# A change to a kernel

A Trainium2 kernel in raw Bass. Each change is traced through the code before it is run; then its result is given, and at the end why.

## The inputs

From the reference program:

~~~python
kernel_name = 'mk_metaformer_d1_conv_nhwc512_r4_fe1062'
_drawn_inputs = setup_inputs
def setup_inputs(seed: int=0):
    np.random.seed(seed)
    _w = jnp.asarray
    def _rec_inputs():
        import jax
        import jax.numpy as jnp
        _gk = jax.random.key(seed)
        x = -0.000125 + 0.9999 * jax.random.normal(jax.random.fold_in(_gk, 1), (16, 16, 16, 128), jnp.float32)
        return x
    x = _rec_inputs()
    def _L0_conv_setup():
        import jax, jax.numpy as jnp
        import numpy as np
        B, H, W, C = (16, 16, 16, 128)
        DIM, VDIM = (64, 64)
        key = jax.random.key(seed)
        ks = jax.random.split(key, 5)
        s = 0.02
        return {'x': jax.random.normal(ks[0], (B, H, W, C), jnp.float32), 'Wq': jax.random.normal(ks[1], (C, DIM), jnp.float32) * s, 'bq': jnp.zeros((DIM,), jnp.float32), 'Wk': jax.random.normal(ks[2], (C, VDIM), jnp.float32) * s, 'bk': jnp.zeros((VDIM,), jnp.float32), 'Wv': jax.random.normal(ks[3], (C, VDIM), jnp.float32) * s, 'bv': jnp.zeros((VDIM,), jnp.float32), 'Wr': jax.random.normal(ks[4], (DIM, C), jnp.float32) * s, 'br': jnp.zeros((C,), jnp.float32)}
    _L0_conv_all = _L0_conv_setup()
    _L0_conv_in = {k: v for k, v in _L0_conv_all.items() if k in ('Wq', 'bq', 'Wk', 'bk', 'Wv', 'bv', 'Wr', 'br')}
    del _L0_conv_all
    def _L0_ffn_setup():
        import jax, jax.numpy as jnp
        import numpy as np
        NUM_EXPERTS = 8
        TOP_K = 2
        key = jax.random.key(seed)
        ks = jax.random.split(key, 6)
        B, S, D, F, E = (2, 512, 128, 384, NUM_EXPERTS)
        scale = 0.02
        return {'x': jax.random.normal(ks[0], (B, S, D), dtype=jnp.float32), 'Wg': jax.random.normal(ks[1], (D, E), dtype=jnp.float32) * scale, 'W1': jax.random.normal(ks[2], (E, D, F), dtype=jnp.float32) * scale, 'W2': jax.random.normal(ks[3], (E, F, D), dtype=jnp.float32) * scale, 'W3': jax.random.normal(ks[4], (E, D, F), dtype=jnp.float32) * scale, 'b3': jax.random.normal(ks[5], (E, F), dtype=jnp.float32) * scale}
    _L0_ffn_all = _L0_ffn_setup()
    _L0_ffn_in = {k: v for k, v in _L0_ffn_all.items() if k in ('Wg', 'W1', 'W2', 'W3', 'b3')}
    del _L0_ffn_all
    return {'x': x, 'L0_conv_Wq': _L0_conv_in['Wq'], 'L0_conv_bq': _L0_conv_in['bq'], 'L0_conv_Wk': _L0_conv_in['Wk'], 'L0_conv_bk': _L0_conv_in['bk'], 'L0_conv_Wv': _L0_conv_in['Wv'], 'L0_conv_bv': _L0_conv_in['bv'], 'L0_conv_Wr': _L0_conv_in['Wr'], 'L0_conv_br': _L0_conv_in['br'], 'L0_ffn_Wg': _L0_ffn_in['Wg'], 'L0_ffn_W1': _L0_ffn_in['W1'], 'L0_ffn_W2': _L0_ffn_in['W2'], 'L0_ffn_W3': _L0_ffn_in['W3'], 'L0_ffn_b3': _L0_ffn_in['b3']}
def setup_inputs(seed=0):
    import zlib
    import numpy as np
    out = dict(_drawn_inputs(seed))
    spreads = {'L0_conv_bq': (0.0, 0.8),
     'L0_conv_bk': (0.0, 0.8),
     'L0_conv_bv': (0.0, 0.8),
     'L0_conv_br': (0.0, 0.1)}
    factors = {'L0_conv_Wq': 8.0,
     'L0_conv_Wk': 8.0,
     'L0_conv_Wv': 8.0,
     'L0_conv_Wr': 8.0,
     'L0_ffn_Wg': 8.0,
     'L0_ffn_W1': 7.884,
     'L0_ffn_W2': 7.832,
     'L0_ffn_W3': 7.863,
     'L0_ffn_b3': 8.0}
    for name, (base, spread) in spreads.items():
        noise = np.random.default_rng([zlib.crc32(name.encode()), seed]).standard_normal(out[name].shape)
        drawn = base * np.exp(spread * noise) if base else spread * noise
        out[name] = jnp.asarray(drawn.astype(out[name].dtype))
    for name, factor in factors.items():
        out[name] = (out[name] * factor).astype(out[name].dtype)
    return out
~~~

## The kernel

This version passes the check below. Parts that the changes do not touch are left out, as marked.

~~~python
from contextlib import ExitStack
import concourse.bass as bass
from concourse import mybir
F32 = mybir.dt.float32
F32R = mybir.dt.float32r
BF16 = mybir.dt.bfloat16
I32 = mybir.dt.int32
U32 = mybir.dt.uint32
ALU = mybir.AluOpType
ACT = mybir.ActivationFunctionType
AX = mybir.AxisListType
P = 128
LN_C_EPS = 1e-6
LN_T_EPS = 1e-5
def ds(start, size):
    return slice(start, start + size) if isinstance(start, int) else bass.ds(start, size)
class Step:
    def __init__(self, pair, offset):
        self.pair, self.offset = pair, offset
        self.par = offset % 2
        self.half = pair + offset // 2
        self.n = pair * 2 + offset
    def shift(self, k):
        return Step(self.pair, self.offset + k)
class Slot:
    def __init__(self, n, ring, tiles):
        self.n, self.size, self.tiles = n, ring, tiles
        self.par = n % 2
        self.ring = n % ring
        self.round = n // ring
    def shift(self, k):
        return Slot(self.n + k, self.size, self.tiles)
    def has(self, k):
        return 0 <= self.n + k < self.tiles
def build(nc, x, Wq, bq, Wk, bk, Wv, bv, Wr, br, Wg, W1, W2, W3, b3, out):
    B, H, W, C = x.shape
    TOK = B * H * W
    NT = TOK // P
    DIM = Wq.shape[1]
    VDIM = Wk.shape[1]
    E, _, F = W1.shape
    TPU = 4
    NU = NT // TPU
    IMG = H * W
    K = 2
    KF = F // P
    CE = C + E
    REGION = TOK + P
    NS = (K * TOK + E * (P - 1)) // P
    SPARE = NS - K * TOK // P
    LOADED_FIRST = 3
    TURNS = {4: {k: k - 2 for k in range(1, 8)},
# ... lines 53 to 56 left out
    FIRST_STEP = 4
    FINAL = 38
    PHASES = ((2, 0, 16), (4, 16, 32), (6, 32, 48), (7, 48, NS))
    PADS_BEHIND = 47
    MOST = max(end - first for _, first, end in PHASES)
    ROW = P + 2
    RING = 16
    RESULTS = 8
    LAST_RING = 4
    DEST, WEIGHT = P, P + 1
# ... lines 67 to 71 left out
    sorted_rows = nc.dram_tensor("sorted_rows", [E * REGION + SPARE * P, ROW], F32)
    result_rows = nc.dram_tensor("result_rows", [K * TOK + (E + SPARE) * P, P], F32)
    with ExitStack() as ctx:
        def sb(name, shape, dt=F32):
            return ctx.enter_context(nc.sbuf_tensor(name, shape, dt))
        def sem(name):
            return ctx.enter_context(nc.semaphore(name))
        bank = [ctx.enter_context(nc.psum_tensor(f"bank{i}", [P, 512], F32)) for i in range(8)]
        ident = sb("ident", [P, P])
        earlier = sb("earlier", [P, P], BF16)
        all_ones = sb("all_ones", [P, P], BF16)
        iota_e = sb("iota_e", [P, E])
        iota_ei = sb("iota_ei", [P, E], I32)
        region_i = sb("region_i", [P, E], I32)
        region = sb("region", [P, E])
        dest_ids = sb("dest_ids", [P, NT, K], I32)
        slot_ids = sb("slot_ids", [1, NS])
        slot_ids_i = sb("slot_ids_i", [1, NS], I32)
        up_to = sb("up_to", [1, E, E])
        b3_in8 = sb("b3_in8", [E, F])
        b3_hi = sb("b3_hi", [E, F], F32R)
        b3_lo = sb("b3_lo", [E, F], F32R)
        b3_parts = sb("b3_parts", [2, E, F], F32R)
        eps = sb("eps", [P, 2, TPU])
        pad_rows = sb("pad_rows", [P, E + SPARE, ROW])
        wkv = sb("wkv", [P, P])
        bkv = sb("bkv", [P, 1])
        wq = sb("wq", [P, DIM])
        bq_col = sb("bq_col", [DIM, 1])
        wr = sb("wr", [DIM, CE])
        br_row = sb("br_row", [2, CE])
        br_hi = sb("br_hi", [2, CE], F32R)
        br_lo = sb("br_lo", [2, CE], F32R)
        br_first = sb("br_first", [2, CE])
        br_parts = sb("br_parts", [2, CE], F32R)
        ones_row = sb("ones_row", [2, P], F32R)
        wq_t = sb("wq_t", [DIM, C])
        wqr = sb("wqr", [P, CE])
        bq_wide = sb("bq_wide", [DIM, P])
        bqr = sb("bqr", [P, CE])
        wg = sb("wg", [P, E])
        wg_mid = sb("wg_mid", [P, E])
        w_down = sb("w_down", [P, E, F])
        w_up = sb("w_up", [P, E, 2, 2, F], F32R)
        x_all = sb("x_all", [P, NT, C])
        x1_all = x_all
        stats = sb("stats", [P, 2, TPU, 6])
        mean_var = sb("mean_var", [P, 2, TPU, 2])
        var_eps = sb("var_eps", [P, 2, TPU])
        log_var = sb("log_var", [P, 2, TPU])
        rough = sb("rough", [P, 2, TPU])
        newton = [sb(f"newton{i}", [P, 2, TPU]) for i in range(2)]
        rstd = sb("rstd", [P, 2, TPU])
        shift = sb("shift", [P, 2, TPU])
# ... lines 126 to 134 left out
        xk = sb("xk", [P, 2 * VDIM])
        mix = sb("mix", [P, 2 * CE])
        row_buf = [sb(f"row_buf{i}", [P, TPU, K, ROW]) for i in range(2)]
        std_x = [sb(f"std_x{i}", [P, TPU]) for i in range(2)]
# ... lines 139 to 182 left out
        UC = TPU * C
# ... lines 184 to 189 left out
        pool_consts = sem("pool_consts")
        dve_consts = sem("dve_consts")
        kv_in = sem("kv_in")
        small_in = sem("small_in")
# ... lines 194 to 257 left out
        pool_steps = sem("pool_steps")
# ... lines 259 to 285 left out
        POOL_CONSTS = 8
        RANK = 2 * CE
        COUNTS = 2 * CE
        EXPERT_LOADS = 16 * 2
        SCATTERS = K * TPU
        block = ctx.enter_context(nc.Block())
        def at_least(eng, semaphore, value):
            if not (isinstance(value, int) and value <= 0):
                eng.wait_ge(semaphore, value)
        def wait_in_front(eng, own, *waits):
            for semaphore, value in waits:
                eng.wait_ge(semaphore, value)
            eng.sem_inc(own, 1)
        def exists(u):
            return 0 <= u.n < NU
        def has_norms(m):
            return 0 <= m.n < NU + 3
        def mean_var_read(n):
            return [] if isinstance(n, int) and n <= 0 else [(shift_ready, n)]
        def wait_norms(eng, m):
            if exists(m.shift(-1)):
                eng.wait_ge(xn_ready, m.n)
            else:
                at_least(eng, tn_ready, m.n - 3)
        def run_units(iteration):
            for i in range(-3, NU + 1):
                iteration(Step(0, i))
        def slot_of_turn(i, k):
            n = TURNS.get(i.n, {}).get(k)
            return None if n is None else Slot(n, RING, NS)
        def late(s):
            return s.n >= FINAL
        def spare(s):
            return late(s) and (s.n - FINAL) % 2 == 1
        def h_of(s):
            return bank[0 if spare(s) else 5][:, 0:F]
        def g_of(s):
            return bank[1 if spare(s) else 6][:, 0:F]
        def act_t_of(s):
            return bank[2 if spare(s) else 7][:, 0:F]
        def rows_t_of(s):
            return bank[3][:, 0:P] if s.n > FINAL else bank[5][:, F:F + P]
        def experts_of_step(i):
            return {-1: (0,), 0: (1, 2), 1: (3, 4), 2: (5, 6, 7)}.get(i.n, ())
        def wait_scattered(eng, u):
            if u.n >= 0:
                eng.wait_ge(scattered[u.par], 16 * SCATTERS * (u.half + 1))
        def pad_region(eng, e):
            n_rows = eng.value_load(count_i[0:1, e:e + 1], min_val=0, max_val=TOK)
            eng.dma_start(sorted_rows[ds(n_rows + e * REGION, P), :], pad_rows[:, e, :]).then_inc(pads_in, 16)
        @block.sync
        def _(sp):
            def load_x(u):
                at_least(sp, x_in[u.par], u.half * 16)
                sp.dma_start(x_all[:, ds(u.n * TPU, TPU), :].rearrange("p (b s) c -> p b (s c)", s=2),
                             x_tok[:, ds(u.n * 2, 2), :]).then_inc(x_in[u.par], 16)
            load_x(Step(0, 0))
            for dst, src in ((wkv[:, 0:VDIM], Wk), (wkv[:, VDIM:P], Wv),
                             (bkv[0:VDIM, :], bk.unsqueeze(1)), (bkv[VDIM:P, :], bv.unsqueeze(1))):
                sp.dma_start(dst, src).then_inc(kv_in, 16)
            for u in range(1, 4):
                load_x(Step(0, u))
            def load_experts_of(first, last, done):
                sp.dma_start(w_raw[:, first:last, 0, :], W1[first:last].rearrange("e c f -> c e f")).then_inc(done, 16)
                sp.dma_start(w_raw[:, first:last, 1, :], W3[first:last].rearrange("e c f -> c e f")).then_inc(done, 16)
            sp.dma_start(b3_in8[:], b3).then_inc(b3_in, 16)
            load_experts_of(0, LOADED_FIRST, early_in)
            for u in range(4, NU):
                load_x(Step(0, u))
            load_experts_of(LOADED_FIRST, E, late_in)
            for k in range(KF):
                sp.dma_start(w_down[:, :, k * C:(k + 1) * C],
                             W2[:, k * P:(k + 1) * P, :].rearrange("e p d -> p e d")).then_inc(down_in, 16)
            sp.wait_ge(pool_consts, POOL_CONSTS)
            for i in range(SPARE):
                first = E * REGION + i * P
                sp.dma_start(sorted_rows[first:first + P, :], pad_rows[:, E + i, :]).then_inc(pads_in, 16)
            for part, done, half in ((b3_hi, b3_hi_ready, 0), (b3_lo, b3_lo_ready, 1)):
                sp.wait_ge(done, 1)
                for e in range(E):
                    sp.dma_start(b3_parts[:].bitcast(F32)[half:half + 1, e, :], part[:].bitcast(F32)[e:e + 1, :]).then_inc(b3_ready, 16)
            def load_rows(s):
                for p, (unit, first, _) in enumerate(PHASES):
                    if s.n == first:
                        if p == len(PHASES) - 1:
                            sp.wait_ge(pads_in, 16 * (E + SPARE))
                        sp.wait_ge(table_ready, p + 1)
                        wait_scattered(sp, Step(0, unit - 1))
                        wait_scattered(sp, Step(0, unit))
                at_least(sp, y_out[s.ring], s.round * 16)
                row = sp.value_load(slot_row[0:1, s.n:s.n + 1], min_val=0, max_val=E * REGION + (SPARE - 1) * P)
                sp.dma_start(xs[s.ring][:], sorted_rows[ds(row, P), :]).then_inc(xs_in[s.ring], 16)
            for n in range(NS):
                load_rows(Slot(n, RING, NS))
                if n == PADS_BEHIND:
                    sp.wait_ge(count_ready, 1)
                    for e in range(E):
                        pad_region(sp, e)
            def load_results(u, k):
                at_least(sp, y_in[u.ring][k], u.round * 16)
                src = result_rows[ds(u.n * TPU * P + k * TOK, TPU * P), :]
                sp.dma_start(both[:, ds((u.n * K + k) * UC, UC)].rearrange("p (b m) -> p b m", b=2),
                             src.rearrange("(b p s) c -> p b (s c)", p=P, s=2)).then_inc(y_in[u.ring][k], 16)
            def load_half(k):
                for u in range(NU):
                    load_results(Slot(u, LAST_RING, NU), k)
            sp.wait_ge(half_table, 1)
            for b in range(RING):
                count = sp.value_load(first_half[0:1, b:b + 1], min_val=16, max_val=16 * ((NS + RING - 1) // RING))
                wait_in_front(sp, waited_sp, (y_out[b], count))
            load_half(0)
            for b in range(RING):
                sp.wait_ge(y_out[b], 16 * ((NS - b + RING - 1) // RING))
            load_half(1)
        @block.tensor
        def _(pe):
            def transpose_wq():
                pe.wait_ge(proj_in, 16 * 3)
                nc.tensor.transpose(bank[7][0:DIM, 0:P], wq[:], ident[:]).then_inc(wq_t_ps, 1)
            def weights_product():
                pe.wait_ge(wq_t_sb, 1)
                pe.wait_ge(wr_logits_sb, 2)
                nc.tensor.matmul(bank[3][:, 0:CE], wq_t[:], wr[:], start=True, stop=True).then_inc(wqr_ps, 1)
                pe.wait_ge(bq_wide_ready, 1)
                nc.tensor.matmul(bank[3][:, CE:2 * CE], bq_wide[:], wr[:], start=True, stop=True).then_inc(wqr_ps, 1)
            def transpose_wr():
                nc.tensor.transpose(bank[3][0:C, 0:DIM], wr[:, 0:C], ident[0:DIM, 0:DIM]).then_inc(wr_t_ps, 1)
            def mean_of_wg():
                pe.wait_ge(small_in, 16 * 3)
                nc.tensor.matmul(bank[6][:, 0:E], mean_of, wg[:], start=True, stop=True).then_inc(wg_mean_ps, 1)
            def logits_of_weights():
                pe.wait_ge(wg_mid_ready, 1)
                pe.wait_ge(wr_t_sb, 1)
                nc.tensor.matmul(bank[3][0:DIM, 2 * CE:2 * CE + E], wr_t, wg_mid[:],
                                 start=True, stop=True).then_inc(wr_logits_ps, 1)
                pe.wait_ge(br_wide_ready, 1)
                nc.tensor.matmul(bank[3][:, 2 * CE + E:2 * CE + 2 * E], br_wide, wg_mid[:],
                                 start=True, stop=True).then_inc(wr_logits_ps, 1)
            def transpose_xn(u):
                pe.wait_ge(xn_ready, u.n + 1)
                at_least(pe, exp_done, u.n)
                for t in range(TPU):
                    last = nc.tensor.transpose(bank[0][:, t * P:(t + 1) * P], xn[u.par][:, t, :], ident[:])
                last.then_inc(xnt_ps, 1)
            def project_kv(u):
                pe.wait_ge(xnt_sb, u.n + 1)
                nc.tensor.matmul(bank[0][:], wkv[:], xn_t[:], start=True, stop=True).then_inc(kv_ps, 1)
            def transpose_probs(u):
                pe.wait_ge(probs_ready, u.n + 1)
                at_least(pe, mix_sb, u.n)
                at_least(pe, count_read, sum(unit + 1 < u.n for unit, _, _ in PHASES))
                for t in range(TPU):
                    last = nc.tensor.transpose(bank[1][:, t * VDIM:(t + 1) * VDIM],
                                               probs[u.par][0:VDIM, t // 2, (t % 2) * P:(t % 2 + 1) * P],
                                               ident[0:VDIM, 0:VDIM])
                last.then_inc(pk_ps, 1)
            def weigh_tokens(u):
                pe.wait_ge(pk_sb, u.n + 1)
                for m in range(2):
                    for s in range(2):
                        last = nc.tensor.matmul(bank[1][:, 3 * P + m * VDIM:3 * P + (m + 1) * VDIM],
                                                xn[u.par][:, 2 * m + s, :],
                                                pk[:, 2 * m + s, :], start=(s == 0), stop=(s == 1))
                last.then_inc(xk_ps, 1)
            def mix_channels(u):
                pe.wait_ge(xk_sb, u.n + 1)
                at_least(pe, wqr_sb, 2)
                for m in range(2):
                    last = nc.tensor.matmul(bank[1][VDIM:P, m * CE:(m + 1) * CE],
                                            xk[:, m * VDIM:(m + 1) * VDIM], wqr[:], start=True, stop=True)
                last.then_inc(mix_ps, 1)
            def spread_br(u):
                at_least(pe, x1_ready, u.n)
                at_least(pe, x_logits_sb, min(u.n + 2, NU))
                at_least(pe, place_steps, u.n * 3 - 2)
                pe.wait_ge(br_ready, 1)
                for m in range(2):
                    nc.tensor.matmul(bank[2 + m][:, 0:2 * CE].rearrange("p (s c) -> p s c", s=2), ones_row[:],
                                     br_parts[:].unsqueeze(1).broadcast_to([2, 2, CE]), start=True, stop=False)
            def attend(u):
                pe.wait_ge(mix_sb, u.n + 1)
                for t in range(TPU):
                    m, s = t // 2, t % 2
                    o = bank[2 + m][:, s * CE:(s + 1) * CE]
                    last = nc.tensor.matmul(o, probs[u.par][VDIM:P, m, s * P:(s + 1) * P],
                                            mix[VDIM:P, m * CE:(m + 1) * CE], start=False, stop=(s == 1))
                last.then_inc(attn_ps, 1)
            def logits_of_x(u):
                at_least(pe, x1_ready, u.n - 1)
                at_least(pe, x_logits_sb, u.n)
                for t in range(TPU):
                    last = nc.tensor.matmul(bank[2][:, RANK + t * E:RANK + (t + 1) * E],
                                            xn_t[:, t * P:(t + 1) * P], wg_mid[:], start=True, stop=True)
                last.then_inc(x_logits_ps, 1)
            def count_rows(p):
                pe.wait_ge(rows_ready, PHASES[p][0] + 1)
                pe.wait_ge(mix_sb, min(PHASES[p][0] + 2, NU))
                nc.tensor.matmul(bank[1][:, COUNTS:COUNTS + E], all_ones[:], seen[:],
                                 start=True, stop=True).then_inc(counts_ps, 1)
            def rank(u):
                pe.wait_ge(member_ready, u.n + 1)
                pe.wait_ge(x1_ready, u.n + 1)
                o = bank[3][:, RANK:RANK + TPU * E]
                nc.tensor.matmul(o, earlier[:], member[:].rearrange("p t e -> p (t e)"),
                                 start=True, stop=False)
                nc.tensor.matmul(o.rearrange("p (t e) -> p t e", e=E), all_ones[:],
                                 seen[:].unsqueeze(1).broadcast_to([P, TPU, E]), start=False, stop=False)
                for t in range(TPU - 1):
                    rest = TPU - 1 - t
                    last = nc.tensor.matmul(o[:, (t + 1) * E:TPU * E].rearrange("p (t e) -> p t e", e=E), all_ones[:],
                                            member[:, t:t + 1, :].broadcast_to([P, rest, E]),
                                            start=False, stop=(rest == 1))
                last.then_inc(rank_ps, 1)
            def keep_busy(n, o=bank[7]):
                for _ in range(n):
                    nc.tensor.matmul(o[:].rearrange("p (a b) -> p a b", a=4), all_ones[:],
                                     all_ones[:].unsqueeze(1).broadcast_to([P, 4, P]), start=True, stop=True)
            def transpose_rows(s):
                if s.n == FINAL + 1:
                    pe.wait_ge(place_steps, 3 * NU)
                pe.wait_ge(xs_in[s.ring], 16 * s.round + 16)
                nc.tensor.transpose(rows_t_of(s), xs[s.ring][:, 0:P], ident[:]).then_inc(xst_ps, 1)
            def up(s, j, e):
                w = [w_up[:, ds(e, 1), j, half, :].rearrange("p a f -> p (a f)") for half in range(2)]
                o = (h_of, g_of)[j](s)
                nc.tensor.matmul(o, xs_hi[s.par][:], w[0], start=True, stop=False)
                nc.tensor.matmul(o, xs_lo[s.par][:], w[0], start=False, stop=False)
                last = nc.tensor.matmul(o, xs_hi[s.par][:], w[1], start=False, stop=(j == 0))
                if j == 1:
                    last = nc.tensor.matmul(o, ones_row[:], b3_parts[:, ds(e, 1), :].rearrange("p a f -> p (a f)"),
                                            start=False, stop=True)
                last.then_inc((h_ps, g_ps)[j], 1)
            def transpose_act(s):
# ... lines 519 to 526 left out
                for k in range(KF):
                    last = nc.tensor.transpose(act_t_of(s)[:, k * P:(k + 1) * P],
                                               act_rows[s.par][:, k * P:(k + 1) * P], ident[:])
                last.then_inc(actt_ps, 1)
            def down(s, e):
                if s.n >= FINAL - 1:
                    pe.wait_ge(act_t_ready, s.n + 1)
                at_least(pe, y_sb, s.n)
                for k in range(KF):
                    last = nc.tensor.matmul(bank[4][:, 0:C], act_t[s.par][:, k * P:(k + 1) * P],
                                            w_down[:, ds(e, 1), k * C:(k + 1) * C].rearrange("p a c -> p (a c)"),
                                            start=(k == 0), stop=(k == KF - 1))
                last.then_inc(y_ps, 1)
            experts = {}
            def load_experts(p):
                _, first, end = PHASES[p]
                pe.wait_ge(table_ready, p + 1)
                _, values = nc.values_load_multi_w_load_instructions(
                    slot_expert[0:1, first:end], engines=(mybir.EngineType.PE,), min_val=0, max_val=E - 1,
                    skip_runtime_bounds_check_because="VectorE clamps slot_expert to 0 .. E-1 when it writes it")
                for i in list(experts):
                    if i < first - 6:
                        del experts[i]
                for i, value in enumerate(values):
                    experts[first + i] = value
# ... lines 552 to 574 left out
            def iteration(i):
# ... lines 576 to 613 left out
                if exists(later):
                    project_kv(later)
            pe.wait_ge(dve_consts, 2)
            keep_busy(10)
            pe.wait_ge(pool_consts, POOL_CONSTS)
# ... lines 619 to 625 left out
        def _(act):
            for dst, src in ((wq[:], Wq), (wr[:, 0:C], Wr), (bq_col[:], bq.unsqueeze(1))):
                act.dma_start(dst, src).then_inc(proj_in, 16)
            for dst, src in ((wg[:], Wg), (br_col, br.unsqueeze(1)), (br_row[:, 0:C], br.partition_broadcast(2))):
                act.dma_start(dst, src).then_inc(small_in, 16)
            nc.scalar.preload_act_table_set("natural_log_exp_and_others")
            def copy_wq():
                act.wait_ge(wq_t_ps, 1)
                nc.scalar.activation(wq_t[:], bank[7][0:DIM, 0:P], ACT.Copy).then_inc(wq_t_sb, 1)
            def copy_products():
                act.wait_ge(wqr_ps, 2)
                nc.scalar.activation(wqr[:], bank[3][:, 0:CE], ACT.Copy).then_inc(wqr_sb, 1)
                nc.scalar.activation(bqr[:], bank[3][:, CE:2 * CE], ACT.Copy).then_inc(wqr_sb, 1)
            def copy_wr_t():
                act.wait_ge(wr_t_ps, 1)
                nc.scalar.activation(wr_t, bank[3][0:C, 0:DIM], ACT.Copy).then_inc(wr_t_sb, 1)
            def copy_logits_of_weights():
                act.wait_ge(wr_logits_ps, 2)
                nc.scalar.activation(wr[:, C:CE], bank[3][0:DIM, 2 * CE:2 * CE + E], ACT.Copy).then_inc(wr_logits_sb, 1)
                nc.scalar.activation(br_row[:, C:CE], bank[3][0:2, 2 * CE + E:2 * CE + 2 * E],
                                     ACT.Copy).then_inc(wr_logits_sb, 1)
            def round_br():
                act.wait_ge(small_in, 16 * 3)
                act.wait_ge(wr_logits_sb, 2)
                act.wait_ge(dve_consts, 2)
                nc.scalar.activation(ones_row[:], all_ones[0:2, :], ACT.Copy)
                nc.scalar.activation(br_hi[:], br_row[:], ACT.Copy).then_inc(br_hi_ready, 1)
            def normalise_x(u):
                act.wait_ge(shift_ready, u.n + 1)
                at_least(act, xk_ps, u.n - 1)
                for t in range(TPU):
                    last = nc.scalar.activation(xn[u.par][:, t, :],
                                                x_all[:, ds(u.n * TPU + t, 1), :].rearrange("p a c -> p (a c)"),
                                                ACT.Identity, bias=shift[:, 0, t:t + 1], scale=rstd[:, 0, t:t + 1])
                last.then_inc(xn_ready, 1)
            def copy_xnt(u):
                act.wait_ge(xnt_ps, u.n + 1)
                at_least(act, x_logits_ps, u.n)
                nc.scalar.activation(xn_t[:], bank[0][:], ACT.Copy).then_inc(xnt_sb, 1)
            def exp_kv(u):
                act.wait_ge(kv_bias, u.n + 1)
                at_least(act, probs_ready, u.n)
                for m in range(2):
                    last = nc.scalar.activation(exps[:, m, :], bank[0][:, m * IMG:(m + 1) * IMG], ACT.Exp,
                                                bias=exp_bias[:, m:m + 1], accum_out=exp_sum[:, m:m + 1])
                last.then_inc(exp_done, 1)
            def normalise_probs(u):
                act.wait_ge(inv_ready, u.n + 1)
                at_least(act, attn_ps, u.n - 1)
                for m in range(2):
                    last = nc.scalar.activation(probs[u.par][:, m, :], exps[:, m, :], ACT.Copy,
                                                scale=inv_sum[:, m:m + 1])
                last.then_inc(probs_ready, 1)
            def copy_pk(u):
                act.wait_ge(pk_ps, u.n + 1)
                at_least(act, xk_ps, u.n)
                nc.scalar.activation(pk[:], bank[1][:, 0:TPU * VDIM].rearrange("p (t v) -> p t v", t=TPU),
                                     ACT.Copy).then_inc(pk_sb, 1)
            def copy_xk(u):
                act.wait_ge(xk_ps, u.n + 1)
                at_least(act, mix_ps, u.n)
                nc.scalar.activation(xk[:], bank[1][:, 3 * P:4 * P], ACT.Copy).then_inc(xk_sb, 1)
            def normalise_t(u):
                act.wait_ge(shift_ready, u.n + 4)
                wait_scattered(act, u.shift(-2))
                for t in range(TPU):
                    last = nc.scalar.activation(
                        row_buf[u.par][:, t, :, 0:C],
                        x1_all[:, ds(u.n * TPU + t, 1), :].broadcast_to([P, K, C]),
                        ACT.Identity, bias=shift[:, 1, t:t + 1], scale=rstd[:, 1, t:t + 1])
                last.then_inc(tn_ready, 1)
            def round_weights(e):
                act.wait_ge(early_in if e < LOADED_FIRST else late_in, EXPERT_LOADS)
                nc.scalar.activation(w_up[:, e, :, 0, :], w_raw[:, e], ACT.Copy).then_inc(up_hi_ready, 1)
            def round_b3():
                act.wait_ge(b3_in, 16)
                nc.scalar.activation(b3_hi[:], b3_in8[:], ACT.Copy).then_inc(b3_hi_ready, 1)
            def rough_rstd(m):
                act.wait_ge(var_ready, m.n + 1)
                at_least(act, shift_ready, m.n)
                nc.scalar.activation(log_var[:], var_eps[:], ACT.Ln).then_inc(log_steps, 1)
                act.wait_ge(log_steps, m.n + 1)
                nc.scalar.activation(rough[:], log_var[:], ACT.Exp, scale=-0.5).then_inc(rough_ready, 1)
            def exp_gap(u):
                act.wait_ge(gap_ready, u.n + 1)
                nc.scalar.activation(gap_exp[:], gap_scaled[:], ACT.Exp).then_inc(gap_exp_ready, 1)
            def copy_rows_t(s):
                act.wait_ge(xst_ps, s.n + 1)
                at_least(act, g_ps, s.n - 1)
                nc.scalar.activation(xs_hi[s.par][:], rows_t_of(s), ACT.Copy).then_inc(xs_hi_ready, 1)
            def silu(s):
                act.wait_ge(h_ps, s.n + 1)
                at_least(act, act_ready, s.n - 1)
                nc.scalar.activation(silu_h[s.par][:], h_of(s), ACT.Silu).then_inc(silu_ready, 1)
            def scale_result(s):
                act.wait_ge(y_ps, s.n + 1)
                if s.has(-RESULTS):
                    last = s.shift(-RESULTS)
                    act.wait_ge(y_out[last.ring], last.round * 16 + 16)
                nc.scalar.activation(ys[s.n % RESULTS][:], bank[4][:, 0:C], ACT.Copy,
                                     scale=xs[s.ring][:, WEIGHT:WEIGHT + 1]).then_inc(y_sb, 1)
            def turn(s):
                if s is None:
                    return
                if s.has(-3):
                    scale_result(s.shift(-3))
                if s.has(1) and s.n >= FINAL:
                    copy_rows_t(s.shift(1))
                if s.has(0):
                    silu(s)
                if s.has(1) and s.n < FINAL:
                    copy_rows_t(s.shift(1))
# ... lines 738 to 783 left out
            run_units(iteration)
            for n in range(FINAL, NS + 3):
                turn(Slot(n, RING, NS))
            def store(u):
                act.wait_ge(res_ready, u.n + 1)
                act.dma_start(out_tok[:, ds(u.n * 2, 2), :],
                              both[:, ds((u.n * K + 1) * UC, UC)].rearrange("p (b m) -> p b m", b=2)
                              ).then_inc(out_done, 16)
            with act.Fori(0, NU // 2) as q:
                store(Step(q, 0))
                store(Step(q, 1))
            act.wait_ge(out_done, 16 * NU)
        @block.vector
        def _(dve):
            nc.vector.memset(eps[:, 0], LN_C_EPS)
            nc.vector.memset(eps[:, 1], LN_T_EPS)
            nc.vector.memset(mean_var[:], 0.0)
            nc.vector.memset(seen[:], 0.0)
            nc.vector.memset(done_rows[:], 0.0)
            nc.vector.memset(mean_of, 1.0 / C)
            nc.vector.memset(all_ones[:], 1.0).then_inc(dve_consts, 1)
            dve.wait_ge(pool_consts, POOL_CONSTS)
            nc.vector.tensor_copy(iota_e[:], iota_ei[:])
            nc.vector.tensor_copy(region[:], region_i[:])
            nc.vector.tensor_copy(ring_up[:], ring_upi[:])
            nc.vector.tensor_copy(slot_ids[:], slot_ids_i[:]).then_inc(dve_consts, 1)
            dve.wait_ge(dve_consts, 2)
            nc.vector.tensor_tensor(up_to[:], iota_e[0:1, :].unsqueeze(1).broadcast_to([1, E, E]),
                                    iota_e[0:1, :].unsqueeze(2).broadcast_to([1, E, E]), ALU.is_le)
            def after(ins, semaphore, value):
                ins.then_inc(semaphore, 1)
                dve.wait_ge(semaphore, value)
            def stats_of_x(u):
                wait_in_front(dve, waited_dve, (x_in[u.par], u.half * 16 + 16))
                for t in range(TPU):
                    last = nc.vector.bn_stats(stats[:, 0, t, :],
                                              x_all[:, ds(u.n * TPU + t, 1), :].rearrange("p a c -> p (a c)"))
                last.then_inc(bn_c_steps, 1)
                wait_in_front(dve, waited_dve, (bn_c_steps, u.n * 2 + 1), *mean_var_read(u.n))
                for t in range(TPU):
                    last = nc.vector.bn_aggr(mean_var[:, 0, t, :], stats[:, 0, t, :])
                last.then_inc(bn_c_steps, 1)
            def stats_of_x1(u):
                wait_in_front(dve, waited_dve, (x1_ready, u.n + 1))
                for t in range(TPU):
                    last = nc.vector.bn_stats(stats[:, 1, t, :],
                                              x1_all[:, ds(u.n * TPU + t, 1), :].rearrange("p a c -> p (a c)"))
                last.then_inc(bn_t_steps, 1)
                wait_in_front(dve, waited_dve, (bn_t_steps, u.n * 2 + 1), *mean_var_read(u.n + 3))
                for t in range(TPU):
                    last = nc.vector.bn_aggr(mean_var[:, 1, t, :], stats[:, 1, t, :])
                last.then_inc(bn_t_steps, 1)
            def add_eps(m):
                at_least(dve, rough_ready, m.n)
                if exists(m):
                    dve.wait_ge(bn_c_steps, m.n * 2 + 2)
                at_least(dve, bn_t_steps, (m.n - 2) * 2)
                nc.vector.tensor_tensor(var_eps[:], mean_var[:, :, :, 1], eps[:], ALU.add).then_inc(var_ready, 1)
            def find_shift(m):
                dve.wait_ge(rough_ready, m.n + 1)
                after(nc.vector.scalar_tensor_tensor(out=newton[0][:], in0=var_eps[:], scalar=-0.5, in1=rough[:],
                                                     op0=ALU.mult, op1=ALU.mult), newton_steps, m.n * 3 + 1)
                after(nc.vector.tensor_tensor(newton[1][:], newton[0][:], rough[:], ALU.mult),
                      newton_steps, m.n * 3 + 2)
                wait_norms(dve, m)
                after(nc.vector.scalar_tensor_tensor(out=rstd[:], in0=newton[1][:], scalar=1.5, in1=rough[:],
                                                     op0=ALU.add, op1=ALU.mult), newton_steps, m.n * 3 + 3)
                nc.vector.tensor_tensor(std_x[m.par][:], var_eps[:, 0], rstd[:, 0], ALU.mult)
                nc.vector.scalar_tensor_tensor(out=shift[:], in0=mean_var[:, :, :, 0], scalar=-1.0, in1=rstd[:],
                                               op0=ALU.mult, op1=ALU.mult).then_inc(shift_ready, 1)
            def split_br():
                dve.wait_ge(br_hi_ready, 1)
                nc.vector.tensor_tensor(br_lo[:], br_row[:], br_hi[:].bitcast(F32), ALU.subtract)
                after(nc.vector.tensor_scalar(br_first[:], br_hi[:].bitcast(F32), ident[0:2, 0:1], None, ALU.mult),
                      br_steps, 1)
                nc.vector.scalar_tensor_tensor(out=br_parts[:], in0=br_lo[:].bitcast(F32), scalar=ident[0:2, 1:2],
                                               in1=br_first[:], op0=ALU.mult, op1=ALU.add).then_inc(br_ready, 1)
            def add_mix_bias(u):
                dve.wait_ge(mix_ps, u.n + 1)
                at_least(dve, attn_ps, u.n)
                nc.vector.tensor_tensor(mix[VDIM:P, :].rearrange("p (m c) -> p m c", m=2),
                                        bank[1][VDIM:P, 0:2 * CE].rearrange("p (m c) -> p m c", m=2),
                                        bqr[VDIM:P, :].unsqueeze(1).broadcast_to([VDIM, 2, CE]),
                                        ALU.add).then_inc(mix_sb, 1)
            def max_kv(u):
                dve.wait_ge(kv_ps, u.n + 1)
                after(nc.vector.tensor_reduce(neg_max[:], bank[0][:].rearrange("p (m n) -> p m n", m=2), AX.X,
                                              ALU.max, negate=True), max_steps, u.n + 1)
                nc.vector.tensor_scalar(exp_bias[:], neg_max[:], bkv[:, 0:1], bkv[:, 0:1],
                                        ALU.subtract, ALU.add).then_inc(kv_bias, 1)
            def invert_sums(u):
                dve.wait_ge(exp_done, u.n + 1)
                at_least(dve, probs_ready, u.n)
                nc.vector.reciprocal(inv_sum[:], exp_sum[:]).then_inc(inv_ready, 1)
            def add_x(u):
                dve.wait_ge(attn_ps, u.n + 1)
                for m in range(2):
                    x = x1_all[:, ds(u.n * TPU + 2 * m, 2), :]
                    last = nc.vector.tensor_tensor(
                        x, bank[2 + m][:, 0:2 * CE].rearrange("p (s c) -> p s c", s=2)[:, :, 0:C], x, ALU.add)
                last.then_inc(x1_ready, 1)
            def scale_x_logits(u):
                dve.wait_ge(x_logits_ps, u.n + 1)
                nc.vector.tensor_tensor(x_logits[u.par][:],
                                        bank[2][:, RANK:RANK + TPU * E].rearrange("p (t e) -> p t e", e=E),
                                        std_x[u.par][:].unsqueeze(2).broadcast_to([P, TPU, E]),
                                        ALU.mult).then_inc(x_logits_sb, 1)
            def add_logits(u):
                dve.wait_ge(attn_ps, u.n + 1)
                dve.wait_ge(x_logits_sb, u.n + 1)
                for m in range(2):
                    last = nc.vector.tensor_tensor(
                        logits[:, 2 * m:2 * m + 2, :],
                        bank[2 + m][:, 0:2 * CE].rearrange("p (s c) -> p s c", s=2)[:, :, C:CE],
                        x_logits[u.par][:, 2 * m:2 * m + 2, :], ALU.add)
                after(last, logits_steps, u.n + 1)
            def choose_pair(u):
                for t in range(TPU):
                    last = nc.vector.max(top[:, t, :], logits[:, t, :])
                after(last, pick_steps, u.n * 3 + 1)
                nc.vector.tensor_tensor(gap[:], top[:, :, 1], top[:, :, 0], ALU.subtract)
            def scale_gap(u):
                dve.wait_ge(shift_ready, u.n + 4)
                nc.vector.tensor_tensor(gap_scaled[:], gap[:], rstd[:, 1], ALU.mult).then_inc(gap_ready, 1)
            def centre_wg():
                dve.wait_ge(small_in, 16 * 3)
                nc.vector.tensor_copy(br_wide, br_col.broadcast_to([C, P])).then_inc(br_wide_ready, 1)
                dve.wait_ge(wg_mean_ps, 1)
                nc.vector.tensor_tensor(wg_mid[:], wg[:], bank[6][:, 0:E], ALU.subtract).then_inc(wg_mid_ready, 1)
            def choose_experts(u):
                for t in range(TPU):
                    last = nc.vector.max_index(top_idx[:, t, :], top[:, t, :], logits[:, t, :])
                after(last, pick_steps, u.n * 3 + 2)
                nc.vector.tensor_tensor(swapped[:], top_idx[:, :, 0], top_idx[:, :, 1], ALU.is_gt)
                after(nc.vector.tensor_tensor(
                    chosen[:], iota_e[:].unsqueeze(1).unsqueeze(1).broadcast_to([P, K, TPU, E]),
                    top_idx[:, :, 0:K].rearrange("p t k -> p k t").unsqueeze(3).broadcast_to([P, K, TPU, E]),
                    ALU.is_equal), pick_steps, u.n * 3 + 3)
                nc.vector.tensor_tensor(member[:], chosen[:, 0], chosen[:, 1], ALU.add).then_inc(member_ready, 1)
            def split_up(e):
                dve.wait_ge(up_hi_ready, e + 1)
                nc.vector.tensor_tensor(w_up[:, e, :, 1, :], w_raw[:, e],
                                        w_up[:].bitcast(F32)[:, e, :, 0, :], ALU.subtract).then_inc(up_lo_ready, 1)
            def split_b3():
                dve.wait_ge(b3_hi_ready, 1)
                nc.vector.tensor_tensor(b3_lo[:], b3_in8[:], b3_hi[:].bitcast(F32),
                                        ALU.subtract).then_inc(b3_lo_ready, 1)
            def weigh_and_place(u):
# ... lines 932 to 943 left out
                after(nc.vector.tensor_tensor(place[:], bank[3][:, RANK:RANK + TPU * E].rearrange("p (t e) -> p t e", e=E),
                                              region[:].unsqueeze(1).broadcast_to([P, TPU, E]), ALU.add),
                      place_steps, u.n * 3 + 1)
                after(nc.vector.tensor_tensor(place_of[:].rearrange("p (k t) e -> p k t e", k=K), chosen[:],
# ... lines 948 to 955 left out
            def link(ins):
                links[0] += 1
                ins.then_inc(table_steps, 1)
            def linked():
                dve.wait_ge(table_steps, links[0])
# ... lines 961 to 1006 left out
            def count_first_half():
                link(nc.vector.tensor_tensor(before_last[:], ring_up[:],
                                             more_end[:, E - 2:E - 1].broadcast_to([1, RING]), ALU.add))
                linked()
                link(nc.vector.tensor_single_scalar(ring_tiles[:], before_last[:], (P * RING).bit_length() - 1,
                                                    ALU.arith_shift_right))
                linked()
                nc.vector.tensor_scalar(first_half[:], ring_tiles[:], 1.0, 16.0, ALU.max,
                                        ALU.mult).then_inc(half_table, 1)
            def split_rows(s):
                dve.wait_ge(xs_hi_ready, s.n + 1)
                nc.vector.tensor_tensor(xs_lo[s.par][:], rows_t_of(s), xs_hi[s.par][:].bitcast(F32),
                                        ALU.subtract).then_inc(xs_lo_ready, 1)
            def gated(s):
                dve.wait_ge(silu_ready, s.n + 1)
                dve.wait_ge(g_ps, s.n + 1)
                at_least(dve, actt_ps, s.n - 1)
                nc.vector.tensor_tensor(act_rows[s.par][:], silu_h[s.par][:], g_of(s),
                                        ALU.mult).then_inc(act_ready, 1)
            def copy_act_t(s):
                dve.wait_ge(actt_ps, s.n + 1)
                at_least(dve, y_ps, s.n - 1)
                nc.vector.tensor_copy(act_t[s.par][:], act_t_of(s)).then_inc(act_t_ready, 1)
            def turn(s):
                if s is None:
                    return
                if s.has(-2):
                    copy_act_t(s.shift(-2))
                if s.has(1):
                    split_rows(s.shift(1))
                if s.has(0):
                    gated(s)
            def iteration(i):
# ... lines 1040 to 1051 left out
                if i.n == -2:
                    dve.wait_ge(proj_in, 16 * 3)
                    nc.vector.tensor_copy(bq_wide[:], bq_col[:].broadcast_to([DIM, P])).then_inc(bq_wide_ready, 1)
                    dve.wait_ge(kv_in, 16 * 4)
                    centre_wg()
# ... lines 1057 to 1101 left out
            def add_half(u, k, done):
                x1 = x1_all[:, ds(u.n * TPU, TPU), :].rearrange("p t c -> p (t c)")
                y = both[:, ds((u.n * K + k) * UC, UC)]
                dve.wait_ge(y_in[u.ring][k], u.round * 16 + 16)
                if k == 1:
                    dve.wait_ge(half_ready, NU)
                nc.vector.tensor_tensor(y if k == 1 else x1, x1, y, ALU.add).then_inc(done, 1)
            for k, done in ((0, half_ready), (1, res_ready)):
                for u in range(NU):
                    add_half(Slot(u, LAST_RING, NU), k, done)
        @block.gpsimd
        def _(pool):
            nc.gpsimd.memset(ident[:], 0.0)
            nc.gpsimd.memset(earlier[:], 1.0)
            nc.gpsimd.memset(pad_rows[:], 0.0).then_inc(pool_steps, 1)
            pool.wait_ge(pool_steps, 1)
            nc.gpsimd.affine_select(out=ident[:], in_=ident[:], compare_op=ALU.not_equal, fill=1.0, base=0,
                                    pattern=[[-1, P]], channel_multiplier=1).then_inc(pool_consts, 1)
            nc.gpsimd.affine_select(out=earlier[:], in_=earlier[:], compare_op=ALU.is_gt, fill=0.0, base=0,
                                    pattern=[[1, P]], channel_multiplier=-1).then_inc(pool_consts, 1)
            nc.gpsimd.iota(iota_ei[:], [[1, E]], base=0, channel_multiplier=0).then_inc(pool_consts, 1)
            nc.gpsimd.iota(region_i[:], [[REGION, E]], base=0, channel_multiplier=0).then_inc(pool_consts, 1)
            nc.gpsimd.iota(dest_ids[:].rearrange("p (b s) k -> p b s k", s=2), [[2 * P, NT // 2], [1, 2], [TOK, K]],
                           base=0, channel_multiplier=2).then_inc(pool_consts, 1)
            nc.gpsimd.iota(slot_ids_i[:], [[P, NS]], base=0, channel_multiplier=0).then_inc(pool_consts, 1)
            nc.gpsimd.iota(ring_upi[:], [[-P, RING]], base=(PHASES[-1][1] + RING - 1) * P,
                           channel_multiplier=0).then_inc(pool_consts, 1)
            nc.gpsimd.iota(pad_rows[:].bitcast(I32)[:, :, DEST], [[P, E + SPARE]], base=K * TOK,
                           channel_multiplier=1).then_inc(pool_consts, 1)
            def scatter_rows(u, first, end):
                if first == 0:
                    wait_in_front(pool, waited_pool, (tn_ready, u.n + 1), (rows_ready, u.n + 1))
                for c in range(first, end):
                    k, t = c // TPU, c % TPU
                    nc.gpsimd.indirect_dma_start(
                        out=sorted_rows.ap(),
                        out_offset=bass.IndirectOffsetOnAxis(ap=position[u.par][:, c:c + 1], axis=0),
                        in_=row_buf[u.par][:, t, k, :], in_offset=None).then_inc(scattered[u.par], 16)
            def scatter_result(s):
                wait_in_front(pool, waited_pool, (y_sb, s.n + 1))
                nc.gpsimd.indirect_dma_start(
                    out=result_rows.ap(),
                    out_offset=bass.IndirectOffsetOnAxis(ap=xs[s.ring][:].bitcast(I32)[:, DEST:DEST + 1], axis=0),
                    in_=ys[s.n % RESULTS][:], in_offset=None).then_inc(y_out[s.ring], 16)
            def turn(s):
                if s is None:
                    return
                if s.has(-4):
                    scatter_result(s.shift(-4))
            def iteration(i):
                old = i.shift(-1)
                for k in range(8):
                    turn(slot_of_turn(i, k))
                    if exists(old) and 3 <= k < 7:
                        scatter_rows(old, 2 * (k - 3), 2 * (k - 2))
# ... lines 1157 to 1159 left out
INPUTS = ("x", "L0_conv_Wq", "L0_conv_bq", "L0_conv_Wk", "L0_conv_bk", "L0_conv_Wv", "L0_conv_bv", "L0_conv_Wr",
          "L0_conv_br", "L0_ffn_Wg", "L0_ffn_W1", "L0_ffn_W2", "L0_ffn_W3", "L0_ffn_b3")
def kernel(**inputs):
    import numpy as np
    import concourse.bacc as bacc
    from concourse.bass_utils import run_bass_kernel_spmd
    nc = bacc.Bacc("TRN2", target_bir_lowering=False, num_devices=1)
    arrays, args = {}, []
    for name in INPUTS:
        a = np.ascontiguousarray(inputs[name])
        arrays[f"{name}_dram"] = a
        args.append(nc.dram_tensor(f"{name}_dram", a.shape, mybir.dt.from_np(a.dtype), kind="ExternalInput").ap())
    out = nc.dram_tensor("out_dram", inputs["x"].shape, F32, kind="ExternalOutput").ap()
# ... lines 1173 to 1176 left out
~~~

## The check

Each version is built for the chip and then run in the instruction-level simulator with its race detector on. The run must end, and the outputs must be finite and agree with the reference within bounds. A version can fail by a data race, a semaphore race, a deadlock, NaN or inf, wrong values, a read of memory that it has not written, or a refusal by the build. The simulator fills memory that was never written with NaN and refuses most reads of bytes that still belong to an earlier tile.

## Change 1, to the kernel above

~~~diff
--- before.py
+++ after.py
@@ -91,7 +91,7 @@
         b3_in8 = sb("b3_in8", [E, F])
         b3_hi = sb("b3_hi", [E, F], F32R)
         b3_lo = sb("b3_lo", [E, F], F32R)
-        b3_parts = sb("b3_parts", [2, E, F], F32R)
+        b3_parts = sb("b3_parts", [P, E, F], F32R)
         eps = sb("eps", [P, 2, TPU])
         pad_rows = sb("pad_rows", [P, E + SPARE, ROW])
         wkv = sb("wkv", [P, P])
@@ -103,8 +103,9 @@
         br_hi = sb("br_hi", [2, CE], F32R)
         br_lo = sb("br_lo", [2, CE], F32R)
         br_first = sb("br_first", [2, CE])
-        br_parts = sb("br_parts", [2, CE], F32R)
-        ones_row = sb("ones_row", [2, P], F32R)
+        br_parts = sb("br_parts", [P, CE], F32R)
+        two_ones = sb("two_ones", [P, P])
+        ones_row = sb("ones_row", [P, P], F32R)
         wq_t = sb("wq_t", [DIM, C])
         wqr = sb("wqr", [P, CE])
         bq_wide = sb("bq_wide", [DIM, P])
@@ -360,6 +361,7 @@
             for i in range(SPARE):
                 first = E * REGION + i * P
                 sp.dma_start(sorted_rows[first:first + P, :], pad_rows[:, E + i, :]).then_inc(pads_in, 16)
+            sp.wait_ge(pool_steps, 2)
             for part, done, half in ((b3_hi, b3_hi_ready, 0), (b3_lo, b3_lo_ready, 1)):
                 sp.wait_ge(done, 1)
                 for e in range(E):
@@ -461,7 +463,7 @@
                 pe.wait_ge(br_ready, 1)
                 for m in range(2):
                     nc.tensor.matmul(bank[2 + m][:, 0:2 * CE].rearrange("p (s c) -> p s c", s=2), ones_row[:],
-                                     br_parts[:].unsqueeze(1).broadcast_to([2, 2, CE]), start=True, stop=False)
+                                     br_parts[:].unsqueeze(1).broadcast_to([P, 2, CE]), start=True, stop=False)
             def attend(u):
                 pe.wait_ge(mix_sb, u.n + 1)
                 for t in range(TPU):
@@ -648,7 +650,7 @@
                 act.wait_ge(small_in, 16 * 3)
                 act.wait_ge(wr_logits_sb, 2)
                 act.wait_ge(dve_consts, 2)
-                nc.scalar.activation(ones_row[:], all_ones[0:2, :], ACT.Copy)
+                nc.scalar.activation(ones_row[:], two_ones[:], ACT.Copy)
                 nc.scalar.activation(br_hi[:], br_row[:], ACT.Copy).then_inc(br_hi_ready, 1)
             def normalise_x(u):
                 act.wait_ge(shift_ready, u.n + 1)
@@ -799,6 +801,9 @@
             nc.vector.memset(eps[:, 1], LN_T_EPS)
             nc.vector.memset(mean_var[:], 0.0)
             nc.vector.memset(seen[:], 0.0)
+            nc.vector.memset(two_ones[:], 0.0)
+            nc.vector.memset(two_ones[0:2, :], 1.0)
+            nc.vector.memset(br_parts[:].bitcast(F32), 0.0)
             nc.vector.memset(done_rows[:], 0.0)
             nc.vector.memset(mean_of, 1.0 / C)
             nc.vector.memset(all_ones[:], 1.0).then_inc(dve_consts, 1)
@@ -856,7 +861,7 @@
                 nc.vector.tensor_tensor(br_lo[:], br_row[:], br_hi[:].bitcast(F32), ALU.subtract)
                 after(nc.vector.tensor_scalar(br_first[:], br_hi[:].bitcast(F32), ident[0:2, 0:1], None, ALU.mult),
                       br_steps, 1)
-                nc.vector.scalar_tensor_tensor(out=br_parts[:], in0=br_lo[:].bitcast(F32), scalar=ident[0:2, 1:2],
+                nc.vector.scalar_tensor_tensor(out=br_parts[0:2, :], in0=br_lo[:].bitcast(F32), scalar=ident[0:2, 1:2],
                                                in1=br_first[:], op0=ALU.mult, op1=ALU.add).then_inc(br_ready, 1)
             def add_mix_bias(u):
                 dve.wait_ge(mix_ps, u.n + 1)
@@ -1128,6 +1133,7 @@
                            channel_multiplier=0).then_inc(pool_consts, 1)
             nc.gpsimd.iota(pad_rows[:].bitcast(I32)[:, :, DEST], [[P, E + SPARE]], base=K * TOK,
                            channel_multiplier=1).then_inc(pool_consts, 1)
+            nc.gpsimd.memset(b3_parts[:].bitcast(F32), 0.0).then_inc(pool_steps, 1)
             def scatter_rows(u, first, end):
                 if first == 0:
                     wait_in_front(pool, waited_pool, (tn_ready, u.n + 1), (rows_ready, u.n + 1))
~~~

### Trace

1. The diff in order.
 - `b3_parts` goes from `[2, E, F]` to `[P, E, F]`, F32R.
 - `br_parts` becomes `[P, CE]` and `ones_row` becomes `[P, P]`; `two_ones` `[P, P]` is new.
 - SP gains `sp.wait_ge(pool_steps, 2)` before the b3 row copies.
 - `spread_br` broadcasts to `[P, 2, CE]`, into banks 2 and 3.
 - `round_br` copies `two_ones[:]` into `ones_row[:]`.
 - VectorE gains three memsets: `two_ones` whole, `two_ones[0:2]`, `br_parts`.
 - `split_br` writes `br_parts[0:2, :]`.
 - GpSimd gains a memset of `b3_parts` that increments `pool_steps`.

2. Space. A tensor with fewer partitions still reserves its bytes on all 128. `b3_parts` costs 8 * 384 * 4 = 12288 bytes per partition before and after. `ones_row` stays at 512 bytes, and `br_parts` stays at 136 * 4 = 544 bytes. The only growth is `two_ones`, 128 * 4 = 512 bytes. The growth is small and some allocations are left out, so no total is formed.

3. Shapes of the matmuls. In `spread_br`, `ones_row[:]` is K=128, M=128. The moving operand is `[128, 2, 136]`, 272 columns, and the output is `bank[2 + m][:, 0:272]` viewed as `[128, 2, 136]`. In `up`, `ones_row[:]` has K=128 and `b3_parts[:, ds(e, 1), :]` rearranges to `[128, 384]`, into the `g_of` bank's 384 columns. Both K sides agree, both operands start at partition 0, and 384 and 272 fit one bank of 512. `ones_row` has no other printed user.

4. Values. `two_ones` is 1 on partitions 0 and 1 and 0 on 2..127, provided the second memset lands last. The bias sum is then row 0 + row 1 + 126 products 0 * 0, which gives hi + lo as before. All rows must be finite, because 0 * NaN is NaN; so every partition of `ones_row`, `br_parts` and `b3_parts` needs a writer.
 - `ones_row`: the full `[P, P]` activation writes it.
 - `br_parts`: the memset covers 128 partitions, then `split_br` covers 0:2.
 - `b3_parts`: the GpSimd memset covers all; the DMAs then write partitions 0 and 1 for e = 0..7.
 No row stays unwritten.

5. Is the `b3_parts` memset ordered against the row DMAs? `pool_steps` first goes to 1 through the `pad_rows` memset, and Pool waits for 1 before it continues. The new memset is issued after that wait and raises it to 2. SP waits for 2, then starts half 0, e = 0, through half 1, e = 7: 16 DMAs, each adding 16 to `b3_ready`. The Trainium skill states that a GpSimd instruction completes when all eight cores' writes have drained, so value 2 covers all 128 partitions. The printed Pool wait is `>= 1`, met before the second increment is issued, so no different increments can meet it. The closing line is `sp.wait_ge(pool_steps, 2)`.

6. Does PE reach `b3_parts` after both? The PE wait on `b3_ready` lies in left-out lines. The number of DMAs and their increments is unchanged, 16 * 16 = 256. Any wait for the full count now also follows the memset through SP. Partitions 2..127 are covered by this chain without an extra PE wait.

7. Could the SP wait form a cycle? Pool reaches its memset after two memsets, one wait on its own step, and eight constants; none of these needs SP. `load_rows` for n = 0 comes later on SP, and Pool's scatters come after the memset. SP had already waited for `pool_consts` 8 just above. No cycle appears.

8. `ones_row` chain. VectorE writes `two_ones` before `all_ones`, whose increment raises `dve_consts` to 1; a later copy raises it to 2. ACT waits `dve_consts` 2, reads `two_ones`, writes `ones_row`, then writes `br_hi` and increments `br_hi_ready`. VectorE waits for that and produces `br_ready`; PE waits `br_ready` before `spread_br`. ACT is strict FIFO, so the increment on `br_hi` stands behind the `ones_row` activation. That activation now has 128 partitions but the same 128 elements per lane. Users in `up` come after unit work on the same PE queue as printed, though the exact place is in left-out lines.

9. `br_parts` on VectorE. The zero memset precedes `dve_consts` 1, and VectorE itself executes `dve.wait_ge(dve_consts, 2)`. `split_br` later waits `br_hi_ready` and `br_steps` 1 before writing `br_parts[0:2, :]`. The zeros are therefore down before the write. In that instruction the output, both inputs and the scalar `ident[0:2, 1:2]` all have two partitions from 0.

10. The two adjacent `two_ones` memsets: can the zeros land after the ones? No wait stands between them, and they overlap on partitions 0 and 1. The Trainium skill describes VectorE as a strict FIFO whose next op does not start until the pipe empties after the previous one. It warns that this gap is not a visibility fence for a read after a write. Here neither memset reads anything, so no stale operand exists. A write-after-write down one pipe in order leaves 1.0 on partitions 0 and 1. Whether the detector nevertheless wants a semaphore for such a pair is not shown by the code; this risk stays open. The third memset, of `br_parts`, touches other bytes.

11. Operand legality. `memset` on GpSimd and VectorE is in SBUF, starting at partition 0. The F32R tensors are written under a `bitcast(F32)` view. Could a non-rounding write feeding an F32R matmul be refused? The row DMAs already write `b3_parts` through `bitcast(F32)`, but for `br_parts` the earlier writer was only the F32R instruction. Zero is exact in any rounding, so values are safe. The Trainium skill does not say whether a memset producer is checked, so a small build risk remains.

12. Concurrent accesses. The GpSimd memset touches only `b3_parts`, and no printed engine accesses it before the SP DMAs. Port sharing with VectorE delays but does not corrupt. PSUM use is unchanged in banks and columns, and `start`/`stop` flags are unchanged.

13. Weighing. Every new row has a writer, the values reduce to the former sums, and the counts match. The riskiest new access is the memset of `b3_parts` against the DMAs and PE; `sp.wait_ge(pool_steps, 2)` closes it. The residual risks are the unsynchronised pair of `two_ones` memsets, as a possible race report, and then the F32 memset into F32R tensors, as a possible refusal. Neither is established, so the forecast is a pass.

Verdict before the run: it passes the check (chance of passing: 75 in 100).

### Result

The version failed with a data race.

~~~text
RaceCondition: Single-core race (core 0)
WRITE(two_ones) without proper synchronization with prior op WRITE(two_ones) which is DVE instruction #5, but this WRITE is only synchronized with DVE instructions through #0.
Prior Instruction I-7578 : DVE Memset out=[dt.float32@two_ones_set:[[128, 128], [1, 128]]] mode=Const constant=0 
Current Instruction I-7579 : DVE Memset out=[dt.float32@two_ones_set:[[128, 2], [1, 128]]] mode=Const constant=1065353216 
~~~

## Trying a fix

Step 10 left this open. I-7579, the ones on `two_ones[0:2]`, overwrites I-7578, DVE instruction #5, while synchronised only through #0. The repair is to put a completed VectorE wait between both memsets and still finish the ones before `dve_consts` reaches 2.

~~~diff
--- before.py
+++ after.py
@@ -803,9 +803,10 @@
             nc.vector.memset(seen[:], 0.0)
             nc.vector.memset(two_ones[:], 0.0)
-            nc.vector.memset(two_ones[0:2, :], 1.0)
             nc.vector.memset(br_parts[:].bitcast(F32), 0.0)
             nc.vector.memset(done_rows[:], 0.0)
             nc.vector.memset(mean_of, 1.0 / C)
             nc.vector.memset(all_ones[:], 1.0).then_inc(dve_consts, 1)
+            dve.wait_ge(dve_consts, 1)
+            nc.vector.memset(two_ones[0:2, :], 1.0)
             dve.wait_ge(pool_consts, POOL_CONSTS)
             nc.vector.tensor_copy(iota_e[:], iota_ei[:])
~~~

The increment on the `all_ones` memset stands behind the zero memset, so the new wait orders the ones after it. The increment to 2 comes later on VectorE, after the ones, and covers ACT's read; no count changes and no cycle forms. The `br_parts` overwrite already follows `dve_consts` 2. What remains is a fault hidden until now, such as the F32R operands or an alias in left-out lines, which weighs little. Chance of passing: 88 in 100.

The patched version passed the check.

The run confirms that the added wait and the moved memset end the race; it does not show how a chip behaves, since the patched version was not run on one. The patch cures the fault and keeps the whole change. The wait also covers the four memsets queued between the zeros and the wait.

## Why change 1 failed

The message supplies the rule: a VectorE write over bytes that an earlier VectorE instruction wrote needs a wait that covers the first, or an explicit drain, between them, even on one queue. Before the change `ones_row` was copied from `all_ones[0:2, :]`, and `all_ones` has one memset, so no such pair existed.

Harm on a chip is not settled and was not run. The Trainium skill's VectorE page warns of stale reads after writes on the same engine and says that an instruction that is not held may start before the pipe empties.

The trace in hindsight. Step 10 found the pair and asked the right question, then closed most of it on "A write-after-write down one pipe in order leaves 1.0". It took the drain as ordering and left out the page's qualification that a next op that is not held starts earlier. Both memsets read nothing and their outputs start in the same quadrant, so the page's held model gives no hold between them.

The printed code showed the discipline before the run: `pool.wait_ge(pool_steps, 1)` separates a memset from the in-place `affine_select`, `after` waits between dependent VectorE instructions, and `dve.wait_ge(dve_consts, 2)` precedes VectorE's own use of `iota_e`. Step 13 then ranked the `b3_parts` memset, which has a wait, above the pair that has none.

Step 7 miscounts: three memsets, of `ident`, `earlier` and `pad_rows`, precede Pool's wait, not two. Its finding of no cycle is unaffected. Step 11's possible refusal of the F32 memset into `br_parts` did not occur; the patched version keeps that memset and passes.

To carry over. When a change makes one VectorE instruction overwrite bytes that an earlier one wrote, as two overlapping memsets do, look for a completed wait between them that covers the first, or an explicit drain. Queue order alone does not satisfy this race detector, and a consumer's later wait does not order the two writes.
